# A change to a kernel

A Trainium2 kernel in raw Bass. Each change is traced through the code before it is run; then its result is given, and at the end why.

## The inputs

From the reference program:

~~~python
kernel_name = 'mk_xattn_ffn_d1_seqx_r2_27e98e'
~~~

The reference program's inputs, by name, type and shape:

~~~text
x: float32 [1, 4096, 512]
ctx_1024: float32 [1, 3202, 512]
L0_xattn_Wq: float32 [512, 512]
L0_xattn_bq: float32 [512]
L0_xattn_Wk: float32 [512, 512]
L0_xattn_bk: float32 [512]
L0_xattn_Wv: float32 [512, 512]
L0_xattn_bv: float32 [512]
L0_xattn_Wo: float32 [512, 512]
L0_xattn_bo: float32 [512]
L0_ffn_W_experts: float32 [8, 512, 512]
L0_ffn_b_experts: float32 [8, 512]
L0_ffn_W_router: float32 [8, 512]
L0_ffn_b_router: float32 [8]
~~~

## The kernel

This version passes the check below. Parts that the changes do not touch are left out, as marked.

~~~python
from contextlib import ExitStack
import concourse.bass as bass
from concourse import mybir
F32 = mybir.dt.float32
F32R = mybir.dt.float32r
U32 = mybir.dt.uint32
I32 = mybir.dt.int32
ALU = mybir.AluOpType
ACT = mybir.ActivationFunctionType
AX = mybir.AxisListType
ds = bass.ds
P = 128
CH = 512
EPS = 1e-5
HEADS, DH = 16, 32
# ... lines 16 to 26 left out
def build_program(nc, x, ctxT, Wq, bq, Wk, bk, Wv, bv, Wo, bo, WeT, be, WrT, br, out):
    L, D = x.shape
    S = ctxT.shape[1]
    KT = D // P
    NG = HEADS // HG
    NC = L // CH
    NSC = -(-S // CH)
    NT = -(-S // P)
    SP_ = NT * P
    LAST = S - (NT - 1) * P
    NE = br.shape[0]
    SCALE = float(DH) ** -0.5
    TPC = CH // P
# ... lines 40 to 43 left out
    v_d = dram("v_scratch", [P, NT, D], F32)
# ... lines 45 to 47 left out
    o_d = dram("o_scratch", [D, L], F32)
    ctx = ExitStack()
    with ctx:
        def sb(name, shape, dt, where=None):
            return (where or ctx).enter_context(nc.sbuf_tensor(name, shape, dt))
        def sem(name):
            return ctx.enter_context(nc.semaphore(name))
        psum = ctx.enter_context(nc.psum_tensor("psum", [P, 8, CH], F32))
        ident = sb("ident", [P, P], F32)
# ... lines 57 to 60 left out
        projections(nc, ExitStack(), sb, sem, psum, ident, ident_ready, unbounded, locals())
        wo_hi = sb("wo_hi", [P, NG, D], F32R)
        wo_lo = sb("wo_lo", [P, NG, D], F32R)
        wr = sb("wr", [P, KT, 2, NE], F32R)
        wr_raw = sb("wr_raw", [P, KT, NE], F32)
        bo_all = sb("bo_all", [P, D], F32)
        br_all = sb("br_all", [P, NE], F32)
        be_st = sb("be_st", [2 * BIAS_STEP + NE, D], F32R)
        o_raw = [sb(f"o_raw{b}", [P, NG, P], F32) for b in range(2)]
        small_in = sem("small_in")
# ... lines 71 to 73 left out
        wo_lo_ready = sem("wo_lo_ready")
        o_in = [sem(f"o_in{b}") for b in range(2)]
        o_stored = sem("o_stored")
        def load_o(sp, b, head):
            o_v = o_d.rearrange("n (k a u r) -> n a k u r", a=HG, u=2, r=P)
            for a in range(HG):
                sp.dma_start(o_raw[b][a * DH:(a + 1) * DH, :, :], o_v[ds(head * DH, DH), a, :, b, :]).then_inc(o_in[b], 16)
        attention(nc, ExitStack(), sb, sem, psum, unbounded, locals())
        experts(nc, ExitStack(), sb, sem, psum, ident, locals())
def projections(nc, mem, sb0, sem, psum, ident, ident_ready, unbounded, g):
    L, D, S, KT, NG, NC, NSC, NT, LAST, TPC = (g[n] for n in "L D S KT NG NC NSC NT LAST TPC".split())
    x, ctxT, kh_d, kl_d, v_d, qh_d, ql_d, shift_d, SCALE = (g[n] for n in "x ctxT kh_d kl_d v_d qh_d ql_d shift_d SCALE".split())
    last_w = S - (NSC - 1) * CH
    with mem:
        def sb(name, shape, dt):
            return sb0(name, shape, dt, mem)
        w_raw = [sb(f"w_raw_{n}", [P, KT, D], F32) for n in "kvq"]
        w_hi = [sb(f"w_hi_{n}", [P, KT, D], F32R) for n in "kvq"]
        w_lo = [sb(f"w_lo_{n}", [P, KT, D], F32R) for n in "kvq"]
        bk_col = sb("bk_col", [P, NG], F32)
        bq_col = sb("bq_col", [P, NG], F32)
        bv_all = sb("bv_all", [P, D], F32)
# ... lines 96 to 100 left out
        v_sb = [sb(f"v_sb{b}", [P, TPC, D], F32) for b in range(2)]
        xn = [sb(f"xn{b}", [P, TPC, D], F32) for b in range(2)]
        stats = sb("stats", [P, TPC, 6], F32)
        mv = sb("mv", [P, TPC, 2], F32)
        var = sb("var", [P, TPC], F32)
        std = sb("std", [P, TPC], F32)
        rstd = sb("rstd", [P, TPC], F32)
# ... lines 108 to 170 left out
        with nc.Block() as block:
            @block.sync
            def _(sp):
# ... lines 174 to 184 left out
                sp.dma_start(bv_all[:], g["bv"].rearrange("(o n) -> o n", o=1).to_broadcast([P, D])).then_inc(bias_in, 16)
# ... lines 186 to 236 left out
            def _(pool):
                pool.memset(ident[:], 0.0).then_inc(ident_ready, 1)
                pool.wait_ge(ident_ready, 1)
                pool.affine_select(out=ident[:], in_=ident[:], compare_op=ALU.not_equal, fill=1.0,
                                   base=0, pattern=[[-1, P]], channel_multiplier=1).then_inc(ident_ready, 1)
                def square(c, b, w, hi, squared, summed):
                    for j in range(NG):
                        pool.wait_ge(hi, c * NG + (j + 1))
                        if j == 0 and summed is not None:
                            pool.wait_ge(*summed)
                        h = o_hi[b][:, j, 0:w].bitcast(F32)
                        pool.tensor_tensor(squares[:, j, 0:w], h, h, ALU.mult).then_inc(squared, 1)
# ... lines 249 to 251 left out
                pool.tensor_tensor(w_lo[2][:], w_raw[2][:], w_hi[2][:].bitcast(F32), ALU.subtract).then_inc(wq_lo_ready, 1)
# ... lines 253 to 263 left out
            def _(act):
                act.wait_ge(w_in[0], 16)
                act.activation(w_hi[0][:], w_raw[0][:], ACT.Copy).then_inc(w_hi_ready, 1)
                def ctx_chunk(c, b, i, w):
                    act.wait_ge(c_in[b], 16 * (i + 1))
                    if not (isinstance(c, int) and c == 0):
# ... lines 270 to 324 left out
            def _(dve):
                def w_low(n):
                    dve.wait_ge(w_hi_ready, n + 1)
                    dve.tensor_tensor(w_lo[n][:], w_raw[n][:], w_hi[n][:].bitcast(F32), ALU.subtract).then_inc(w_lo_ready, 1)
                def ctx_low(c, b, w):
                    dve.wait_ge(c_hi, c + 1)
                    dve.tensor_tensor(a_lo[b][:, :, 0:w], raw[b][:, :, 0:w], a_hi[b][:, :, 0:w].bitcast(F32),
                                      ALU.subtract).then_inc(c_lo, 1)
                def k_low(c, b, w):
                    for j in range(NG):
                        dve.wait_ge(k_hi, c * NG + (j + 1))
                        dve.scalar_tensor_tensor(out=o_lo[b][:, j, 0:w], in0=psum[:, j, 0:w], scalar=bk_col[:, j:j + 1],
                                                 in1=o_hi[b][:, j, 0:w].bitcast(F32), op0=ALU.add, op1=ALU.subtract).then_inc(k_lo, 1)
# ... lines 338 to 368 left out
                def ln(c, b, i):
# ... lines 370 to 382 left out
                    for t in range(TPC):
                        step(dve.bn_aggr(mv[:, t, :], stats[:, t, :]), t == TPC - 1)
                    dve.tensor_scalar(var[:], mv[:, :, 1], EPS, None, ALU.add).then_inc(var_ready, 1)
                    dve.wait_ge(std_ready, c + 1)
                    step(dve.reciprocal(rstd[:], std[:]))
                    step(dve.tensor_tensor(tmp[:], rstd[:], rstd[:], ALU.mult))
                    step(dve.tensor_tensor(tmp[:], tmp[:], var[:], ALU.mult))
                    step(dve.tensor_scalar(tmp[:], tmp[:], -0.5, 1.5, ALU.mult, ALU.add))
                    step(dve.tensor_tensor(rstd[:], rstd[:], tmp[:], ALU.mult))
                    assert n[0] == LN_STEPS
                    for t in range(TPC):
                        ins = dve.tensor_scalar(xn[b][:, t, :], xn[b][:, t, :], mv[:, t, 0:1], rstd[:, t:t + 1],
                                                ALU.subtract, ALU.mult)
                    ins.then_inc(xn_ready, 1)
                def x_low(c, b):
                    for k in range(KT):
                        dve.wait_ge(x_hi, c * KT + (k + 1))
                        dve.tensor_tensor(a_lo[b][:, k, :], psum[:, k, :], a_hi[b][:, k, :].bitcast(F32),
                                          ALU.subtract).then_inc(x_lo, 1)
                def q_low(c, b):
                    for j in range(NG):
                        dve.wait_ge(q_hi, c * NG + (j + 1))
                        dve.scalar_tensor_tensor(out=o_lo[b][:, j, :], in0=psum[:, 4 + j, :], scalar=bq_col[:, j:j + 1],
                                                 in1=o_hi[b][:, j, :].bitcast(F32), op0=ALU.add, op1=ALU.subtract).then_inc(q_lo, 1)
# ... lines 407 to 432 left out
                dve.tensor_tensor(norms[:], k_norm[:], q_norm[:], ALU.mult).then_inc(folded, 1)
# ... lines 434 to 436 left out
                dve.tensor_scalar(neg_bound[:], ones_row[:], bound[:], -1.0, ALU.mult, ALU.mult).then_inc(neg_ready, 1)
                dve.tensor_scalar(too_wide[:], bound[:], WIDEST / SCALE, None, ALU.is_le).then_inc(fold, 1)
                dve.wait_ge(fold, 3)
                dve.tensor_scalar(too_wide[:], too_wide[:], -1.0, 1.0, ALU.mult, ALU.add).then_inc(fold, 1)
# ... lines 441 to 444 left out
            def _(pe):
                def products(bank, m, n, lhs, rhs):
                    terms = [(k, a, b) for k in range(KT) for a, b in ((0, 0), (0, 1), (1, 0))]
                    for q, (k, a, b) in enumerate(terms):
                        mm = pe.matmul(psum[0:m, bank, 0:n], lhs[a](k), rhs[b](k), start=q == 0, stop=q == len(terms) - 1)
                    return mm
                def sum_squares(c, bank, w, squared, summed):
                    pe.wait_ge(squared, (c + 1) * NG)
                    for j in range(NG):
                        mm = pe.matmul(psum[:, bank, 0:w], of_head[:, j, :], squares[:, j, 0:w], start=j == 0, stop=j == NG - 1)
                    mm.then_inc(summed, 1)
                def k_products(c, b, w):
                    if not (isinstance(c, int) and c == 0):
# ... lines 458 to 464 left out
                def v_products(c, b, w):
                    pe.wait_ge(v_out, c * TPC)
                    for t in range(-(-w // P)):
                        products(4 + t, P, D, [lambda k, A=A: A[b][:, k, t * P:(t + 1) * P] for A in (a_hi, a_lo)],
# ... lines 469 to 487 left out
                def turn(c, b):
                    if not (isinstance(c, int) and c < 2):
                        pe.wait_ge(q_searched, c - 1)
                    pe.wait_ge(xn_ready, c + 1)
                    pe.wait_ge(x_lo, c * KT)
                    for k in range(KT):
                        for t in range(TPC):
                            mm = pe.transpose(psum[:, k, t * P:(t + 1) * P], xn[b][:, t, k * P:(k + 1) * P], ident[:])
                        mm.then_inc(x_turned, 1)
# ... lines 497 to 506 left out
                turn(0, 0)
# ... lines 508 to 511 left out
                def q_chunk(c, b):
                    q_products(c, b, range(half))
                    if not (isinstance(c, int) and c == 0):
                        sum_squares(c - 1, Q_SUM_BANK, CH, q_squared, q_summed)
                    if not (isinstance(c, int) and c == NC - 1):
                        turn(c + 1, 1 - b)
# ... lines 518 to 526 left out
                pe.transpose(psum[0:1, K_SUM_BANK, 0:P], norms[:], ident[:]).then_inc(norms_turned, 1)
def attention(nc, mem, sb0, sem, psum, unbounded, g):
    S, SP_, NG, NC, NT, LAST, SCALE, D = (g[n] for n in "S SP_ NG NC NT LAST SCALE D".split())
    kh_d, kl_d, v_d, qh_d, ql_d, shift_d, o_d = (g[n] for n in "kh_d kl_d v_d qh_d ql_d shift_d o_d".split())
    NE, be_in = g["NE"], g["be_in"]
    NIT = NG * NC
    NP = 2 * NT
    ROWS = 3 * DH
# ... lines 535 to 537 left out
    TPC = CH // P
    with mem:
        def sb(name, shape, dt):
            return sb0(name, shape, dt, mem)
# ... lines 542 to 550 left out
        o_sb = sb("o_sb", [P, CH], F32)
# ... lines 552 to 581 left out
        small_in, wo_in, wo_hi_ready, wo_lo_ready, o_stored, q_stored, shift_stored = (
            g[n] for n in "small_in wo_in wo_hi_ready wo_lo_ready o_stored q_stored shift_stored".split())
        wo_hi, wo_lo, wr_raw, wr, bo_all, br_all, be_st = (g[n] for n in "wo_hi wo_lo wr_raw wr bo_all br_all be_st".split())
# ... lines 585 to 607 left out
        with nc.Block() as block:
            @block.gpsimd
            def _(pool):
# ... lines 611 to 613 left out
                def step(it):
                    for k, t in enumerate(on_pool[1:]):
                        if k == pool_adds // 2 and isinstance(it, int):
                            pool.wait_ge(wo_hi_ready, 3)
                            pool.tensor_tensor(wo_lo[:], wo_raw[:], wo_hi[:].bitcast(F32), ALU.subtract).then_inc(wo_lo_ready, 1)
                            pool.tensor_tensor(wr[:, :, 1, :], wr_raw[:], wr[:, :, 0, :].bitcast(F32), ALU.subtract).then_inc(wo_lo_ready, 1)
                            pool.wait_ge(wo_lo_ready, 2)
                            third = slice(2 * BIAS_STEP, 2 * BIAS_STEP + NE)
                            pool.tensor_tensor(be_st[third], be_raw[third], be_st[third].bitcast(F32), ALU.subtract).then_inc(wo_lo_ready, 1)
                            pool.wait_ge(wo_lo_ready, 3)
# ... lines 624 to 632 left out
                with pool.Fori(1, NIT) as it:
                    step(it)
            @block.sync
            def _(sp):
                def stored():
# ... lines 638 to 640 left out
                with sp.If(sp.value_load(unbounded[0:1, 0:1], min_val=0, max_val=1) == 1):
                    stored()
# ... lines 643 to 652 left out
                    sp.wait_ge(ma_stored, NIT * HG * 16)
                def queries(it, b):
                    load_q(sp, b, it, q_in[b])
                    if isinstance(it, int) and it == 0:
                        stored()
                    sp.dma_start(q_st[SH:SH + 1, b, :, :].bitcast(F32),
                                 shift_d.rearrange("(o h) j l -> o h (j l)", o=1)[:, :, ds(it * CH, CH)]).then_inc(q_in[b], 16)
                def keys(j, before, n):
                    a, m = pieces[n]
                    if before is not None:
                        sp.wait_ge(s_ready, before * NP + 2 * (a + m))
                    load_k(sp, j, a * P, min((a + m) * P, S) - a * P, k_in[n])
                def values(j, before, n):
                    a, m = pieces[n]
                    if before is not None:
# ... lines 668 to 670 left out
                    if n == K_PIECES - 1:
                        if before is None:
                            sp.wait_ge(filled, FILLS)
                        sp.dma_start(v_st[0:LAST, NT - 1, :], v_d[0:LAST, NT - 1, ds(j * P, P)]).then_inc(v_in[n], 16)
                def keys_values(j, before):
                    for n in range(K_PIECES):
                        keys(j, before, n)
                        values(j, before, n)
                def result(j, c, it):
                    sp.wait_ge(o_final, it + 1)
                    sp.dma_start(o_d[ds(j * P, P), ds(c * CH, CH)], o_sb[:]).then_inc(o_stored, 16)
                def step(j, c, b, reload, more=True):
                    it = j * NC + c
                    if more:
                        sp.wait_ge(s_ready, it * NP)
                        queries(it + 1, 1 - b)
                    if reload:
                        keys_values(j + 1, it)
                    result(j, c, it)
                keys(0, None, 0)
                queries(0, 0)
                for n in range(K_PIECES):
                    if n > 0:
                        keys(0, None, n)
                    values(0, None, n)
                sp.dma_start(wo_raw[:], g["Wo"].rearrange("(j p) n -> p j n", p=P)).then_inc(wo_in, 16)
                sp.dma_start(wr_raw[:], g["WrT"].rearrange("(k p) e -> p k e", p=P)).then_inc(wo_in, 16)
                sp.dma_start(bo_all[:], g["bo"].rearrange("(o n) -> o n", o=1).to_broadcast(list(bo_all.shape))).then_inc(small_in, 16)
                sp.dma_start(br_all[:], g["br"].rearrange("(o n) -> o n", o=1).to_broadcast(list(br_all.shape))).then_inc(small_in, 16)
                for n in range(3):
                    sp.dma_start(be_raw[n * BIAS_STEP:n * BIAS_STEP + NE], g["be"]).then_inc(be_in, 16)
                def group(j, last):
                    with sp.Fori(0, NC // 2 - 1) as i:
                        for b in range(2):
                            step(j, i * 2 + b, b, False)
                    step(j, NC - 2, 0, False)
                    step(j, NC - 1, 1, not last, not last)
                with sp.Fori(0, NG - 1) as j:
                    group(j, False)
                sp.wait_ge(o_stored, NC * 16)
# ... lines 711 to 716 stand in the diff
                def step(it):
                    first = isinstance(it, int)
                    for n in range(NP):
                        t, half = divmod(n, 2)
                        if first and n == NP // 3:
                            act.wait_ge(wo_in, 32)
                            act.activation(wo_hi[:], wo_raw[:], ACT.Copy).then_inc(wo_hi_ready, 1)
                            act.activation(wr[:, :, 0, :], wr_raw[:], ACT.Copy).then_inc(wo_hi_ready, 1)
                            act.wait_ge(be_in, 48)
                            act.activation(be_st[:], be_raw, ACT.Copy).then_inc(wo_hi_ready, 1)
                        act.wait_ge(s_ready, it * NP + (n + 1))
                        if half == 0:
                            ago, u = before(p_slot, t)
                            if not (first and ago):
                                act.wait_ge(pv_done, (it + ago) * NT + (u + 1))
                                if u in add_of:
                                    act.wait_ge(added, (it + ago) * adds + add_of[u])
                                if u in pool_add_of:
                                    act.wait_ge(pool_added, (it + ago) * pool_adds + pool_add_of[u])
                        nc.scalar.activation(probs[:, p_slot[t], 2 * half:2 * half + 2, :],
                                             psum[:, 2 * s_slot[n]:2 * s_slot[n] + 2, :], ACT.Exp, scale=SCALE).then_inc(exp_done, 1)
                step(0)
                with act.Fori(1, NIT) as it:
                    step(it)
            @block.vector
            def _(dve):
                dve.memset(k_st[:, :, S:SP_].bitcast(F32), 0.0).then_inc(filled, 1)
                dve.memset(v_st[:, NT - 1, :], 0.0).then_inc(filled, 1)
                dve.memset(ones[:], 1.0).then_inc(filled, 1)
                dve.memset(be_raw, 0.0).then_inc(filled, 1)
                fill_rows(dve, (HG // 2, HG))
                with dve.If(dve.value_load(unbounded[0:1, 0:1], min_val=0, max_val=1) == 1):
                    with dve.Fori(0, NIT) as it:
                        k = 0
                        for t in range(TPC):
                            for h in range(HG):
                                for half in range(2):
                                    k += 1
                                    dve.wait_ge(ma_mm, it * (TPC * HG * 2) + k)
                                    w = 4 * CH if half == 0 else S - 4 * CH
# ... lines 757 to 763 left out
                        dve.tensor_scalar(neg[:], mxx[:], -1.0, None, ALU.mult).then_inc(ma_neg, 1)
                def add(it, b, k):
                    t = on_dve[k + 1]
                    n = P
                    if t is None:
# ... lines 769 to 776 left out
                    if k == 0:
                        if not (isinstance(it, int) and it < 2):
# ... lines 779 to 784 left out
                    if t is None:
                        dve.wait_ge(added, (it + 1) * adds)
                        dve.sem_inc(pool_taken, 1)
                def fetch(it):
                    dve.wait_ge(pv_done, (it + 1) * NT)
                    dve.wait_ge(o_stored, it * 16)
                    nc.vector.tensor_copy(o_sb[:], psum[:, O_BANK, :]).then_inc(o_left, 1)
                def divide(it):
# ... lines 793 to 796 left out
                    nc.vector.tensor_tensor(o_sb[:], o_sb[:], recip[:], ALU.mult).then_inc(o_final, 1)
                def step(it, b):
                    for k in range(adds):
                        add(it, b, k)
                        if k == DIVIDE_AT and not (isinstance(it, int) and it == 0):
# ... lines 802 to 804 left out
                dve.wait_ge(wo_lo_ready, 3)
                with dve.Fori(0, NIT // 2 - 1) as i:
                    step(i * 2 + 1, 1)
                    step(i * 2 + 2, 0)
                step(NIT - 1, 1)
                divide(NIT - 1)
            @block.tensor
            def _(pe):
                with pe.If(pe.value_load(unbounded[0:1, 0:1], min_val=0, max_val=1) == 1):
                    with pe.Fori(0, NG) as j:
                        with pe.Fori(0, NC) as c:
# ... lines 816 to 819 left out
                            for t in range(TPC):
                                for h in range(HG):
                                    for half in range(2):
# ... lines 823 to 827 left out
                                        for b in range(4 * half, min(4 * half + 4, -(-S // CH))):
                                            w = min(CH, S - b * CH)
                                            mm = pe.matmul(psum[:, b, 0:w], q_st[0:ROWS, 0, h, t * P:(t + 1) * P],
                                                           k_st[0:ROWS, h, b * CH:b * CH + w], start=True, stop=True)
                                        mm.then_inc(ma_mm, 1)
                def scores(it, b, i_of, t, first=False):
# ... lines 834 to 839 left out
                    for half in range(2):
# ... lines 841 to 844 left out
                        for h in (2 * half, 2 * half + 1):
                            mm = nc.tensor.matmul(psum[:, 2 * s_slot[n] + h % 2, :], k_st[:, h, t * P:(t + 1) * P],
                                                  q_st[:, b, h, :], start=True, stop=True)
                        mm.then_inc(s_ready, 1)
                def over_keys(bank, lhs, rhs, start, stop):
                    for h in range(HG):
                        mm = nc.tensor.matmul(psum[h * DH:(h + 1) * DH, bank, :], lhs(h), rhs(h), start=start, stop=stop)
                    return mm
                def weigh(it, i, t):
                    if t in piece_of:
                        n = piece_of[t]
                        pe.wait_ge(v_in[n], (i // (NC // 2) + 1) * (16 * (1 + (n == K_PIECES - 1))))
                    pe.wait_ge(exp_done, it * NP + (2 * t + 2))
                    if t == 0:
                        pe.wait_ge(o_left, it)
                    p = p_slot[t]
                    over_keys(O_BANK, lambda h: v_st[:, t, h * DH:(h + 1) * DH], lambda h: probs[:, p, h, :], t == 0,
                              t == NT - 1).then_inc(pv_done, 1)
                def sum_up(it, b):
                    pe.wait_ge(added, (it + 1) * adds)
                    pe.wait_ge(inverted, it)
                    over_keys(SUM_BANK, lambda h: ones[:], lambda h: sums[b][:, h, :], True, True).then_inc(sums_ready, 1)
                pe.wait_ge(filled, FILLS)
                def step(it, b, i, i_next):
                    first = isinstance(it, int) and it == 0
                    for t in range(NT):
                        if t + LAG < NT:
                            scores(it, b, i, t + LAG, first)
                        elif i_next is not None:
                            scores(it + 1, 1 - b, i_next, t + LAG - NT)
                        weigh(it, i, t)
                        if t == SUMS_AT and not first:
                            sum_up(it - 1, 1 - b)
                for t in range(LAG):
                    scores(0, 0, 0, t, True)
                step(0, 0, 0, 0)
                with pe.Fori(0, NIT // 2 - 1) as i:
                    step(i * 2 + 1, 1, i, i + 1)
                    step(i * 2 + 2, 0, i + 1, i + 1)
                step(NIT - 1, 1, NIT // 2 - 1, None)
                sum_up(NIT - 1, 1)
def experts(nc, mem, sb0, sem, psum, ident, g):
    L, D, KT, NG, NE = (g[n] for n in "L D KT NG NE".split())
# ... lines 888 to 894 stand in the diff
    WO_BANK, T_BANK, R_BANK, B_BANK = 4, 5, 6, 7
    with mem:
        def sb(name, shape, dt):
# ... lines 898 to 904 stand in the diff
            return [sb(f"{name}{b}", shape, dt) for b in range(2)]
        xb = two("xb", [P, D], F32)
# ... lines 907 to 913 stand in the diff
        w = two("w", [P, NE], F32)
        w_st = sb("w_st", [P, PARTS], F32R)
        wT = sb("wT", [PARTS, P], F32R)
        stats = sb("stats3", [P, 6], F32)
        mv = sb("mv3", [P, 2], F32)
        row_numbers = sb("row_numbers", [P, 8], F32)
        var, std, rstd, tmp, neg_top, total, inv = (row_numbers[:, n:n + 1] for n in range(7))
        logits = sb("logits", [P, NE], F32)
        top = sb("top", [P, 8], F32)
        top_at = sb("top_at", [P, 8], U32)
        top_at_f = sb("top_at_f", [P, 2], F32)
        ex = sb("ex", [P, NE], F32)
        chosen1 = sb("chosen1", [P, NE], F32)
        chosen = sb("chosen", [P, NE], F32)
        we_in = [sem(f"we_in{e}") for e in range(NE)]
        hi_ready = sem("hi_ready")
        lo_ready = [sem(f"lo_ready{b}") for b in range(2)]
        numbered = sem("numbered")
        x_in = [sem(f"x_in3{b}") for b in range(2)]
        att_hi = sem("att_hi_done")
        att_lo = sem("att_lo_done")
        xb_done = sem("xb_done")
        wo_mm = sem("wo_mm")
        chain = sem("chain")
        stats_ready = sem("stats_ready3")
        y_done = sem("y_done")
        var_ready = sem("var_ready3")
        std_ready = sem("std_ready3")
        yn_ready = sem("yn_ready")
        turned = sem("turned")
        yh_done = sem("yh_done")
        yl_done = sem("yl_done")
        r_mm = sem("r_mm")
        logits_ready = sem("logits_ready")
        neg_ready = sem("neg_ready")
        ex_ready = sem("ex_ready")
        w_ready = sem("w_ready")
        w_turned = sem("w_turned")
        w_zeroed = sem("w_zeroed")
        wT_ready = sem("wT_ready")
        b_mm = sem("b_mm")
        begun = sem("begun")
        e_mm = sem("e_mm")
        mixed = sem("mixed")
        stored = [sem(f"stored{b}") for b in range(2)]
        CHAIN = 15
        def pairs_of_tiles(eng, body):
            for b in range(2):
                body(b, b, 0, 2)
            with eng.Fori(1, NTL // 2 - 1) as h:
                for b in range(2):
                    body(h * 2 + b, b, h, 2)
            for b in range(2):
                body(NTL - 2 + b, b, NTL // 2 - 1, 1 - b)
        with nc.Block() as block:
            @block.sync
            def _(sp):
                def load_x(i, b):
                    sp.dma_start(xb[b][:], x[ds(i * P, P), :]).then_inc(x_in[b], 16)
                for b in range(2):
                    load_x(b, b)
                for e in range(NE):
                    if e >= LANDINGS:
# ... lines 977 to 983 stand in the diff
                        load_o(sp, b, h + 1)
                        sp.wait_ge(y_done, i + 1)
                        load_x(i + 2, b)
                    sp.wait_ge(mixed, (i + 1) * NE)
                    sp.dma_start(out[ds(i * P, P), :], acc[b][:]).then_inc(stored[b], 16)
                pairs_of_tiles(sp, tile)
                for b in range(2):
                    sp.wait_ge(stored[b], 16 * (NTL // 2))
            @block.gpsimd
            def _(pool):
                pool.iota(number[:], [[1, NE]], base=0, channel_multiplier=0, allow_small_or_imprecise_dtypes=True).then_inc(numbered, 1)
                pool.wait_ge(small_in, 32)
                def inputs(i, b, h):
                    pool.wait_ge(x_in[b], (h + 1) * 16)
                    if not (isinstance(i, int) and i < 2):
                        pool.wait_ge(wo_mm, i - 1)
                    pool.tensor_tensor(xb[b][:], xb[b][:], bo_all[:], ALU.add).then_inc(xb_done, 1)
                    pool.wait_ge(att_hi, i + 1)
                    pool.tensor_tensor(o_lo[b][:], o_raw[b][:], o_hi[b][:].bitcast(F32), ALU.subtract).then_inc(att_lo, 1)
                inputs(0, 0, 0)
                inputs(1, 1, 0)
                for e in range(1, NE, 2):
                    pool.wait_ge(hi_ready, e + 1)
                    pool.tensor_tensor(we_lo[:, :, e, :], we_raw[e % LANDINGS][:], we_hi[:, :, e, :].bitcast(F32),
                                       ALU.subtract).then_inc(lo_ready[1], 1)
                with pool.Fori(1, NTL // 2) as h:
                    for b in range(2):
                        inputs(h * 2 + b, b, h)
            @block.scalar
            def _(act):
                def att_split(i, b, h):
                    act.wait_ge(o_in[b], (h + 1) * (16 * HG))
                    if not (isinstance(i, int) and i < 2):
                        act.wait_ge(wo_mm, i - 1)
                    act.activation(o_hi[b][:], o_raw[b][:], ACT.Copy).then_inc(att_hi, 1)
                def root(i):
                    act.wait_ge(var_ready, i + 1)
                    act.activation(std[:], var[:], ACT.Sqrt).then_inc(std_ready, 1)
                def y_split(i, b):
                    act.wait_ge(turned, i + 1)
                    act.activation(y_hi[b][:], psum[:, T_BANK, :].rearrange("p (k n) -> p k n", k=KT), ACT.Copy).then_inc(yh_done, 1)
                def exps(i):
                    act.wait_ge(neg_ready, i + 1)
                    act.activation(ex[:], logits[:], ACT.Exp, bias=neg_top[:], accum_out=total[:]).then_inc(ex_ready, 1)
                def expert_hi(e):
                    act.wait_ge(we_in[e], 16)
                    act.activation(we_hi[:, :, e, :], we_raw[e % LANDINGS][:], ACT.Copy).then_inc(hi_ready, 1)
# ... lines 1031 to 1051 stand in the diff
                        att_split(i + 2, b, h + 1)
# ... lines 1053 to 1059 stand in the diff
                        dve.wait_ge(chain, i * CHAIN + n[0])
                    dve.wait_ge(wo_mm, i + 1)
                    dve.wait_ge(xb_done, i + 1)
                    dve.tensor_tensor(y[b][:], psum[:, WO_BANK, :], xb[b][:], ALU.add).then_inc(y_done, 1)
                    dve.wait_ge(y_done, i + 1)
                    dve.bn_stats(stats[:], y[b][:]).then_inc(stats_ready, 1)
                    dve.wait_ge(numbered, 1)
                    dve.wait_ge(stats_ready, i + 1)
                    step(dve.bn_aggr(mv[:], stats[:]))
                    dve.tensor_scalar(var[:], mv[:, 1:2], EPS, None, ALU.add).then_inc(var_ready, 1)
                    dve.wait_ge(std_ready, i + 1)
                    step(dve.reciprocal(rstd[:], std[:]))
                    step(dve.tensor_tensor(tmp[:], rstd[:], rstd[:], ALU.mult))
# ... lines 1073 to 1079 stand in the diff
                                      y_hi[b][:].bitcast(F32), ALU.subtract).then_inc(yl_done, 1)
                def route(i, b, n):
                    def step(ins):
                        n[0] += 1
                        ins.then_inc(chain, 1)
                        dve.wait_ge(chain, i * CHAIN + n[0])
                    dve.wait_ge(r_mm, i + 1)
                    step(dve.tensor_tensor(logits[:], psum[:, R_BANK, 0:NE], br_all[:], ALU.add))
                    dve.tensor_tensor(logits[:], psum[:, R_BANK, NE:2 * NE], logits[:], ALU.add).then_inc(logits_ready, 1)
                    dve.wait_ge(numbered, 1)
                    dve.wait_ge(logits_ready, i + 1)
                    step(dve.max(top[:], logits[:]))
                    dve.tensor_scalar(neg_top[:], top[:, 0:1], -1.0, None, ALU.mult).then_inc(neg_ready, 1)
                    step(dve.max_index(top_at[:], top[:], logits[:]))
                    step(dve.tensor_copy(top_at_f[:], top_at[:, 0:2]))
                    step(dve.tensor_scalar(chosen1[:], number[:], top_at_f[:, 0:1], None, ALU.is_equal))
                    dve.scalar_tensor_tensor(out=chosen[:], in0=number[:], scalar=top_at_f[:, 1:2], in1=chosen1[:],
                                             op0=ALU.is_equal, op1=ALU.add).then_inc(chain, 1)
                    n[0] += 1
                    dve.wait_ge(ex_ready, i + 1)
                    dve.reciprocal(inv[:], total[:]).then_inc(chain, 1)
                    n[0] += 1
                    dve.wait_ge(chain, i * CHAIN + n[0])
                    step(dve.scalar_tensor_tensor(out=w[b][:], in0=ex[:], scalar=inv[:], in1=chosen[:],
                                                  op0=ALU.mult, op1=ALU.mult))
                    dve.wait_ge(w_turned, i)
                    step(dve.tensor_copy(w_st[:, 0:NE], w[b][:]))
                    assert n[0] == CHAIN
                    dve.tensor_copy(w_st[:, 2 * BIAS_STEP:PARTS], w[b][:]).then_inc(w_ready, 1)
                    dve.tensor_tensor(w_st[:, BIAS_STEP:BIAS_STEP + NE], w[b][:], w_st[:, 0:NE].bitcast(F32), ALU.subtract).then_inc(w_ready, 1)
# ... lines 1110 to 1118 stand in the diff
                        if e == 0:
                            dve.wait_ge(begun, i + 1)
                        else:
                            dve.wait_ge(mixed, i * NE + e)
                        dve.wait_ge(e_mm, i * NE + (e + 1))
                        dve.scalar_tensor_tensor(out=acc[b][:], in0=psum[:, e % ROUND, :], scalar=w[b][:, e:e + 1],
                                                 in1=acc[b][:], op0=ALU.mult, op1=ALU.add).then_inc(mixed, 1)
                def expert_lo(e):
                    dve.wait_ge(hi_ready, e + 1)
                    dve.tensor_tensor(we_lo[:, :, e, :], we_raw[e % LANDINGS][:], we_hi[:, :, e, :].bitcast(F32),
                                      ALU.subtract).then_inc(lo_ready[0], 1)
                dve.wait_ge(small_in, 32)
                dve.wait_ge(numbered, 1)
# ... lines 1132 to 1148 stand in the diff
                    if left:
                        after_turn(i + 1, 1 - b)
                    if isinstance(i, int) and i == 0:
                        expert_lo(6)
                    mix(i, b, (2, 3))
                    if left:
                        route(i + 1, 1 - b, n)
                    mix(i, b, (4, 5, 6))
                    if left:
# ... lines 1158 to 1164 stand in the diff
                def products(out_ap, lhs, rhs, parts):
                    terms = [(k, a, b) for k in range(parts) for a, b in ((0, 0), (0, 1), (1, 0))]
                    for q, (k, a, b) in enumerate(terms):
                        mm = pe.matmul(out_ap, lhs[a](k), rhs[b](k), start=q == 0, stop=q == len(terms) - 1)
                    return mm
                def project(i, b):
                    pe.wait_ge(att_hi, i + 1)
                    pe.wait_ge(att_lo, i + 1)
# ... lines 1173 to 1183 stand in the diff
                    pe.wait_ge(yl_done, i + 1)
                    pe.wait_ge(wT_ready, i)
                    for k in range(KT):
                        pe.matmul(psum[:, R_BANK, 0:2 * NE], y_hi[b][:, k, :], wr[:, k, :, :].rearrange("p h e -> p (h e)"), start=k == 0, stop=False)
                    for k in range(KT):
                        mm = pe.matmul(psum[:, R_BANK, 0:NE], y_lo[b][:, k, :], wr[:, k, 0, :], start=False, stop=k == KT - 1)
                    mm.then_inc(r_mm, 1)
                def turn_w(i, b):
                    pe.wait_ge(w_ready, (i + 1) * 2)
                    pe.transpose(psum[0:PARTS, R_BANK, P:2 * P], w_st[:].bitcast(F32), ident[:]).then_inc(w_turned, 1)
                def biases(i):
                    pe.wait_ge(wT_ready, i + 1)
                    pe.wait_ge(begun, i)
                    pe.matmul(psum[:, B_BANK, :], wT[:], be_st[:], start=True, stop=True).then_inc(b_mm, 1)
                def expert(i, b, es):
                    for e in es:
                        if isinstance(i, int) and i == 0:
                            pe.wait_ge(hi_ready, e + 1)
                            pe.wait_ge(lo_ready[e % 2], e // 2 + 1)
                        if e >= ROUND:
                            pe.wait_ge(mixed, i * NE + (e - ROUND + 1))
                        elif e == 0 and not (isinstance(i, int) and i == 0):
                            pe.wait_ge(mixed, i * NE)
                        products(psum[:, e % ROUND, :], [lambda k, A=A: A[b][:, k, :] for A in (y_hi, y_lo)],
# ... lines 1208 to 1214 stand in the diff
                        project(i + 1, 1 - b)
                    expert(i, b, (0, 1))
                    if isinstance(i, int) and i == 0:
# ... lines 1218 to 1224 stand in the diff
                    expert(i, b, (4, 5, 6))
                    if left:
                        turn_w(i + 1, 1 - b)
                    expert(i, b, (7,))
                    if left:
                        biases(i + 1)
                pairs_of_tiles(pe, tile)
_DRAM = ["x", "ctxT", "Wq", "bq", "Wk", "bk", "Wv", "bv", "Wo", "bo", "WeT", "be", "WrT", "br"]
def kernel(x, ctx_1024, L0_xattn_Wq, L0_xattn_bq, L0_xattn_Wk, L0_xattn_bk, L0_xattn_Wv, L0_xattn_bv,
           L0_xattn_Wo, L0_xattn_bo, L0_ffn_W_experts, L0_ffn_b_experts, L0_ffn_W_router, L0_ffn_b_router):
    import numpy as np
    import concourse.bacc as bacc
    from concourse.bass_utils import run_bass_kernel_spmd
    x, ctx = np.asarray(x)[0], np.asarray(ctx_1024)[0]
    experts_in_out = np.asarray(L0_ffn_W_experts).transpose(2, 0, 1)
    def columns(bias):
        return np.asarray(bias).reshape(-1, P).T
    laid_out = [
        x, ctx.T, L0_xattn_Wq, columns(L0_xattn_bq), L0_xattn_Wk, columns(L0_xattn_bk), L0_xattn_Wv, L0_xattn_bv,
        L0_xattn_Wo, L0_xattn_bo, experts_in_out.reshape(experts_in_out.shape[0], -1), L0_ffn_b_experts,
        np.asarray(L0_ffn_W_router).T, L0_ffn_b_router,
    ]
    nc = bacc.Bacc("TRN2", target_bir_lowering=False, num_devices=1)
    arrays, aps = {}, []
    for name, a in zip(_DRAM, laid_out):
        a = np.ascontiguousarray(a)
        arrays[f"in_{name}"] = a
        aps.append(nc.dram_tensor(f"in_{name}", a.shape, mybir.dt.from_np(a.dtype), kind="ExternalInput").ap())
    out = nc.dram_tensor("out", x.shape, F32, kind="ExternalOutput").ap()
    build_program(nc, *aps, out)
    r = run_bass_kernel_spmd(nc, [arrays], core_ids=[0])
    return r.results[0]["out"][None]
~~~

## The check

Each version is built for the chip and then run in the instruction-level simulator with its race detector on. The run must end, and the outputs must be finite and agree with the reference within bounds. A version can fail by a data race, a semaphore race, a deadlock, NaN or inf, wrong values, a read of memory that it has not written, or a refusal by the build. The simulator fills memory that was never written with NaN and refuses most reads of bytes that still belong to an earlier tile.

## Change 1, to the kernel above

~~~diff
--- before.py
+++ after.py
@@ -711,6 +711,7 @@
                 for b in range(2):
                     g["load_o"](sp, b, 0)
                 group(NG - 1, True)
+                sp.wait_ge(o_stored, NIT * 16)
             @block.scalar
             def _(act):
                 act.preload_act_table(ACT.Exp)
@@ -888,7 +889,7 @@
     x, out, WeT, load_o = (g[n] for n in "x out WeT load_o".split())
     wo_hi, wo_lo, wr, bo_all, br_all, be_st, o_raw = (g[n] for n in "wo_hi wo_lo wr bo_all br_all be_st o_raw".split())
     PARTS = be_st.shape[0]
-    small_in, o_in, o_stored, wo_lo_ready = (g[n] for n in "small_in o_in o_stored wo_lo_ready".split())
+    small_in, o_in, wo_lo_ready = (g[n] for n in "small_in o_in wo_lo_ready".split())
     NTL = L // P
     assert NTL == 2 * HEADS
     ROUND = 4
@@ -898,7 +899,7 @@
             return sb0(name, shape, dt, mem)
         we_hi = sb("we_hi", [P, KT, NE, D], F32R)
         we_lo = sb("we_lo", [P, KT, NE, D], F32R)
-        LANDINGS = 2
+        LANDINGS = 3
         we_raw = [sb(f"we_raw{b}", [P, KT, D], F32) for b in range(LANDINGS)]
         number = sb("number", [P, NE], F32)
         def two(name, shape, dt):
@@ -907,7 +908,6 @@
         o_hi = two("att_hi", [P, NG, P], F32R)
         o_lo = two("att_lo", [P, NG, P], F32R)
         y = two("y", [P, D], F32)
-        yn = sb("yn", [P, D], F32)
         y_hi = two("y_hi", [P, KT, P], F32R)
         y_lo = two("y_lo", [P, KT, P], F32R)
         acc = two("acc", [P, D], F32)
@@ -977,7 +977,6 @@
                         sp.wait_ge(hi_ready, e - LANDINGS + 1)
                         sp.wait_ge(lo_ready[(e - LANDINGS) % 2], (e - LANDINGS) // 2 + 1)
                     sp.dma_start(we_raw[e % LANDINGS][:], WeT[:, e * D:(e + 1) * D].rearrange("(k p) n -> p k n", p=P)).then_inc(we_in[e], 16)
-                sp.wait_ge(o_stored, g["NG"] * g["NC"] * 16)
                 def tile(i, b, h, left):
                     if left == 2:
                         sp.wait_ge(att_lo, i + 1)
@@ -1031,21 +1030,20 @@
                 att_split(0, 0, 0)
                 att_split(1, 1, 0)
                 expert_hi(0)
+                expert_hi(1)
                 root(0)
-                expert_hi(1)
                 y_split(0, 0)
                 expert_hi(2)
+                exps(0)
                 expert_hi(3)
-                exps(0)
                 expert_hi(4)
-                expert_hi(5)
                 def tile(i, b, h, left):
                     if left == 0:
                         return
                     root(i + 1)
                     if isinstance(i, int) and i == 0:
-                        expert_hi(6)
-                        expert_hi(7)
+                        for e in (5, 6, 7):
+                            expert_hi(e)
                     y_split(i + 1, 1 - b)
                     exps(i + 1)
                     if left == 2:
@@ -1053,7 +1051,7 @@
                 pairs_of_tiles(act, tile)
             @block.vector
             def _(dve):
-                def before_turn(i, b, n):
+                def before_turn(i, b, h, n):
                     def step(ins):
                         n[0] += 1
                         ins.then_inc(chain, 1)
@@ -1073,7 +1071,9 @@
                     step(dve.tensor_tensor(tmp[:], tmp[:], var[:], ALU.mult))
                     step(dve.tensor_scalar(tmp[:], tmp[:], -0.5, 1.5, ALU.mult, ALU.add))
                     step(dve.tensor_tensor(rstd[:], rstd[:], tmp[:], ALU.mult))
-                    dve.tensor_scalar(yn[:], y[b][:], mv[:, 0:1], rstd[:], ALU.subtract, ALU.mult).then_inc(yn_ready, 1)
+                    if h is not None:
+                        dve.wait_ge(stored[b], h * 16)
+                    dve.tensor_scalar(acc[b][:], y[b][:], mv[:, 0:1], rstd[:], ALU.subtract, ALU.mult).then_inc(yn_ready, 1)
                 def after_turn(i, b):
                     dve.wait_ge(yh_done, i + 1)
                     dve.tensor_tensor(y_lo[b][:], psum[:, T_BANK, :].rearrange("p (k n) -> p k n", k=KT),
@@ -1110,9 +1110,8 @@
                 def copy_wT(i):
                     dve.wait_ge(w_turned, i + 1)
                     dve.tensor_copy(wT[:], psum[0:PARTS, R_BANK, P:2 * P]).then_inc(wT_ready, 1)
-                def begin(i, b, h):
+                def begin(i, b):
                     dve.wait_ge(b_mm, i + 1)
-                    dve.wait_ge(stored[b], h * 16)
                     dve.tensor_tensor(acc[b][:], psum[:, B_BANK, :], y[b][:], ALU.add).then_inc(begun, 1)
                 def mix(i, b, es):
                     for e in es:
@@ -1132,17 +1131,17 @@
                 n = [0]
                 dve.memset(w_st[:].bitcast(F32), 0.0).then_inc(w_zeroed, 1)
                 dve.wait_ge(w_zeroed, 1)
-                before_turn(0, 0, n)
                 expert_lo(0)
+                before_turn(0, 0, None, n)
                 after_turn(0, 0)
                 expert_lo(2)
                 route(0, 0, n)
                 copy_wT(0)
-                begin(0, 0, 0)
+                begin(0, 0)
                 def tile(i, b, h, left):
                     n = [0]
                     if left:
-                        before_turn(i + 1, 1 - b, n)
+                        before_turn(i + 1, 1 - b, None if isinstance(i, int) and i == 0 else h + b, n)
                     if isinstance(i, int) and i == 0:
                         expert_lo(4)
                     mix(i, b, (0, 1))
@@ -1158,7 +1157,7 @@
                         copy_wT(i + 1)
                     mix(i, b, (7,))
                     if left:
-                        begin(i + 1, 1 - b, h + b)
+                        begin(i + 1, 1 - b)
                 pairs_of_tiles(dve, tile)
             @block.tensor
             def _(pe):
@@ -1173,11 +1172,11 @@
                     pe.wait_ge(y_done, i)
                     products(psum[:, WO_BANK, :], [lambda j, A=A: A[b][:, j, :] for A in (o_hi, o_lo)],
                              [lambda j, W=W: W[:, j, :] for W in (wo_hi, wo_lo)], NG).then_inc(wo_mm, 1)
-                def turn(i):
+                def turn(i, b):
                     pe.wait_ge(yn_ready, i + 1)
                     pe.wait_ge(yl_done, i)
                     for k in range(KT):
-                        mm = pe.transpose(psum[:, T_BANK, k * P:(k + 1) * P], yn[:, k * P:(k + 1) * P], ident[:])
+                        mm = pe.transpose(psum[:, T_BANK, k * P:(k + 1) * P], acc[b][:, k * P:(k + 1) * P], ident[:])
                     mm.then_inc(turned, 1)
                 def route(i, b):
                     pe.wait_ge(yh_done, i + 1)
@@ -1208,7 +1207,7 @@
                                  [lambda k, W=W: W[:, k, e, :] for W in (we_hi, we_lo)], KT).then_inc(e_mm, 1)
                 pe.wait_ge(wo_lo_ready, 3)
                 project(0, 0)
-                turn(0)
+                turn(0, 0)
                 route(0, 0)
                 def tile(i, b, h, left):
                     if left:
@@ -1218,7 +1217,7 @@
                         turn_w(0, 0)
                         biases(0)
                     if left:
-                        turn(i + 1)
+                        turn(i + 1, 1 - b)
                     expert(i, b, (2, 3))
                     if left:
                         route(i + 1, 1 - b)
~~~

### Trace

1. Hunks in order.
- Attention sync: adds `sp.wait_ge(o_stored, NIT * 16)` at the end.
- Experts unpacking: `o_stored` dropped.
- `LANDINGS` goes from 2 to 3: a third `we_raw` buffer, and `e % LANDINGS` changes everywhere.
- `yn` removed.
- Experts sync: the wait on `o_stored` removed.
- ACT: `expert_hi(1)` moves before `root(0)`, `exps(0)` before `expert_hi(3)`, and `expert_hi(5)` into tile 0.
- DVE: `before_turn` takes `h`, waits `stored[b]`, writes `acc[b]` instead of `yn`; `begin` loses its `stored` wait; `expert_lo(0)` precedes `before_turn(0, ...)`.
- PE: `turn` takes `b` and transposes `acc[b]`.

2. Is the moved `o_stored` wait satisfiable and sufficient? `result` adds 16 per iteration, over NG groups of NC, and NIT = NG*NC. All results are issued before the wait. `fetch(it)` needs only `it * 16`, so nothing waits on this new line in return. `load_o(sp, b, h + 1)` in experts runs on the same queue after it, so `o_d` is complete. The wait also ends the last DMA read of `o_sb` before the attention tensors are released, and the larger `we_raw` may lie there. Closed by `sp.wait_ge(o_stored, NIT * 16)`.

3. Does the third landing fit? D = HEADS*DH = 512, KT = 4; HG*DH fills 128 partitions, so HG = 4 and NG = 4. WrT and the PE's `expert(i, b, (7,))` give NE = 8. The bias slices at 0, BIAS_STEP, 2*BIAS_STEP suggest 32, so PARTS = 72 (its value is left out). Bytes per partition in experts:
- `we_hi`, `we_lo`: 65536 each; `we_raw`: 3*8192 = 24576; together 155648.
- `xb`, `att_hi`, `att_lo`, `y`, `y_hi`, `y_lo`, `acc`: 7*4096 = 28672; running 184320.
- `number` 32, `w` 64, `w_st` 288, `wT` 512, `stats` 24, `mv` 8, `row_numbers` 32, `logits` 32, `top` 32, `top_at` 32, `top_at_f` 8, `ex` 32, `chosen1` 32, `chosen` 32: 1160; running 185480.
Outer: `ident` 512, `wo_hi` and `wo_lo` 16384, `wr` 256, `wr_raw` 128, `bo_all` 2048, `br_all` 32, `be_st` 2048, `o_raw` 4096: 25504. Sum 210984. The Trainium skill, in "SBUF — State Buffer", gives about 208 KiB usable. About 1,800 bytes remain for padding and the outer tensors in lines 57 to 60, of which `unbounded` is read as one element. With `yn` (2048) it would be over; without it the printed sum fits. The hidden lines leave some risk.

4. Are the landing reloads guarded? Expert e replaces e-3. e=3: hi_ready >= 1, lo_ready[0] >= 1 (expert 0). e=4: hi >= 2, lo_ready[1] >= 1 (expert 1). e=5: hi >= 3, lo_ready[0] >= 2 (expert 2). e=6: hi >= 4, lo_ready[1] >= 2 (expert 3). e=7: hi >= 5, lo_ready[0] >= 3 (expert 4). ACT issues highs in order 0..7, DVE lows 0,2,4,6 and Pool lows 1,3,5,7, so each count names the right expert. Each `we_in[e]` is a separate semaphore at 16. Closed by `(e - LANDINGS) // 2 + 1`.

5. Does the new startup order deadlock?
- DVE `expert_lo(0)` waits hi 1. ACT reaches `expert_hi(0)` after two `att_split`, which need only `o_in`. It passes.
- `before_turn(0)` needs wo_mm 1 (PE `project(0, 0)`, fed by att_hi and Pool's att_lo) and std_ready 1. ACT's `root(0)` comes after `expert_hi(1)`, whose data is an unguarded load. It passes.
- `y_split(0, 0)` waits turned 1; PE `turn(0, 0)` waits yn_ready 1. Then DVE `after_turn`, then `expert_lo(2)` waits hi 3, and `expert_hi(2)` stands before `exps(0)`. DVE `route` then gives neg_ready 1, and `exps(0)` passes.
- ACT highs 3 and 4: loads 3 and 4 need lows 0 and 1, both done independently.
- `begin(0, 0)` needs b_mm 1: PE needs `project(1)` (y_done 1), then experts 0 and 1 with lows 0 and 1, `turn_w`, `biases`. It passes.

6. Tile 0. ACT `root(1)` waits var_ready 2, from DVE's `before_turn(1)`. ACT then needs loads 5, 6, 7. Load 7 needs low 4, which DVE issues right after `before_turn(1)`; that waits hi 5, and `expert_hi(4)` precedes ACT's tile. Load 6 needs low 3 on Pool, with hi 4 present. So highs 5, 6, 7 pass before `y_split(1)`. DVE does `mix` of 0 and 1, then `after_turn(1)` waits yh_done 2, which needs PE `turn(1, 1)`; that stands after experts 0, 1 and `biases(0)`. DVE `expert_lo(6)` needs hi 7, present. PE experts 4, 5, 6 need mixed 1, 2, 3 and low 6, and DVE reaches them: mixed 3 comes with `mix(i, b, (2, 3))`. PE `route(1)` precedes them and feeds DVE `route(1)`. No cycle.

7. Does `acc[b]` hold an unstored result when the normalised row is written? In tile i = 2h+b, `before_turn(i+1, 1-b)` waits stored[1-b] >= (h+b)*16. i=1 (h=0, b=1): buffer 0, 16, tile 0's store. i=2 (h=1, b=0): buffer 1, 16, tile 1's. Middle i=15 (h=7, b=1): buffer 0, 8 stores, tiles 0 to 14. i=30 (h=15, b=0): buffer 1, 15 stores, tiles 1 to 29. For row tiles 0 and 1 the buffers are fresh and `None` skips the wait. Only one store per buffer is in flight, because the next needs DVE past this wait, so the count cannot be met by mixed completions, the hazard that "DMA: Bandwidth & Descriptors" warns of.

8. Can this earlier wait hang? DVE in tile i waits for the store of tile i-1. Sync's `tile(i-1)` needs att_lo i, y_done i and mixed i*NE, all produced by the end of DVE's tile i-1 or by Pool's earlier inputs. It also issues x for row i+1 before that store, so Pool's xb_done i+2 is not blocked. No cycle.

9. Can `begin` overwrite `acc` while PE still transposes it? `turn` increments turned on its last transpose, ACT's `y_split` waits it, and DVE's `after_turn` waits yh_done for the same row before `begin`. The chain also orders the two DVE writes. `mix` of tile i touches acc[b], while the row in flight is in acc[1-b]. `begin` then writes all of acc[1-b], adding `y`, so no normalised value leaks into the output. The DVE writes of mixed rows are complete through the store's own mixed wait.

10. Operand legality: `acc` is F32 [P, D] in SBUF, same as `yn`, so transpose and tensor_scalar keep their forms. All calls of `turn`, `before_turn` and `begin` match their new signatures. The chain count is unchanged at 15, since the `stored` wait increments nothing.

11. Weighing: no fault was met. The riskiest new access is the write of the normalised row into `acc[b]`, closed by `dve.wait_ge(stored[b], h * 16)` with h+b. The residual risk is the SBUF total, with under 2 KiB for hidden outer tensors. The forecast is a pass.

Verdict before the run: it passes the check (chance of passing: 88 in 100).

### Result

The version passed the check.

## Why change 1 passed

A near version read memory that it had not written, or went out of bounds:

~~~text
RuntimeError: Attempt to read data for sbuf tensor o_sb (id: 70) accessed memory that's potentially conflicting with
  - w_st (line 52, 
~~~

From that version to this one:

~~~diff
--- before.py
+++ after.py
@@ -712,4 +712,5 @@
                     g["load_o"](sp, b, 0)
                 group(NG - 1, True)
+                sp.wait_ge(o_stored, NIT * 16)
             @block.scalar
             def _(act):
@@ -889,5 +890,5 @@
     wo_hi, wo_lo, wr, bo_all, br_all, be_st, o_raw = (g[n] for n in "wo_hi wo_lo wr bo_all br_all be_st o_raw".split())
     PARTS = be_st.shape[0]
-    small_in, o_in, o_stored, wo_lo_ready = (g[n] for n in "small_in o_in o_stored wo_lo_ready".split())
+    small_in, o_in, wo_lo_ready = (g[n] for n in "small_in o_in wo_lo_ready".split())
     NTL = L // P
     assert NTL == 2 * HEADS
@@ -977,5 +978,4 @@
                         sp.wait_ge(lo_ready[(e - LANDINGS) % 2], (e - LANDINGS) // 2 + 1)
                     sp.dma_start(we_raw[e % LANDINGS][:], WeT[:, e * D:(e + 1) * D].rearrange("(k p) n -> p k n", p=P)).then_inc(we_in[e], 16)
-                sp.wait_ge(o_stored, g["NG"] * g["NC"] * 16)
                 def tile(i, b, h, left):
                     if left == 2:
~~~

The fragile place is the handover of SBUF from `attention` to `experts`. The last `result` issues `sp.dma_start(o_d[...], o_sb[:])`, and that DMA may still be reading `o_sb` when the attention block ends. In the near version its completion was awaited only inside the experts sync stream, by `sp.wait_ge(o_stored, g["NG"] * g["NC"] * 16)`. That wait holds the sync engine alone, while DVE can already be at `dve.memset(w_st[:].bitcast(F32), 0.0)`. The message, printed here only in part, names `o_sb` against `w_st`.

Here `sp.wait_ge(o_stored, NIT * 16)` stands at the end of the attention sync stream, so the block cannot end before the store has read `o_sb`. NIT is NG * NC, so the count is every `result`.

The starting kernel kept its wait in the experts too. Likely its layout protected it: by the printed sizes, with BIAS_STEP 32, both pools on one base and no padding, an `o_sb` overlapping `w_st` starts at least 182368 bytes into the pool, while the old experts tensors end at 179336. The third landing (8192 more) less `yn` (2048) moved `w_st` to 184416.

The rule, that released bytes may not be rewritten while a DMA still reads them, rests on the message; the Trainium skill page on DMA adds that only the full completion count shows a DMA done.

On a chip. No chip run of this version is shown, and a pass in the simulator leaves that open.

The trace in hindsight. The forecast was right. Step 2 decided it: it saw that the moved wait ends the last read of `o_sb` before release. Step 2 only guessed the new owner ("may lie there", of `we_raw`); the near run names `w_st`. Step 11 ranked the write into `acc[b]` as the riskiest new access, while the near run failed at the handover of `o_sb`. The SBUF sum in step 3, 210984 bytes of about 208 KiB with about 1,800 left, recounts correctly but rested on unprinted BIAS_STEP and outer tensors; the pass settles that the kernel fits. It also settles, for the simulator, the doubts on deadlock in steps 5, 6 and 8 and on the reuse of `acc[b]` in steps 7 and 9. That the block end joins the engines was assumed, and the two runs agree with it.

To carry over. When a change grows or drops tensors in a later SBUF scope, check that each DMA still reading the earlier scope's tensors is awaited before that scope's block ends, or that each engine that rewrites those bytes in the next block is ordered behind such a wait, because a wait on one engine in the next block does not by itself hold the others.
